# A change to a kernel

A Trainium2 kernel in raw Bass. Each change is traced through the code before it is run; then its result is given, and at the end why.

## The inputs

The reference program's inputs, by name, type and shape:

~~~text
x: float32 [3125, 256]
src: int32 [100000]
dst: int32 [100000]
edge_attr_64: float32 [100000, 64]
edge_weight: float32 [100000]
L0_gnn_W1: float32 [256, 256]
L0_gnn_att_src1: float32 [4, 64]
L0_gnn_att_dst1: float32 [4, 64]
L0_gnn_b1: float32 [256]
L0_gnn_W2: float32 [256, 256]
L0_gnn_att_src2: float32 [4, 64]
L0_gnn_att_dst2: float32 [4, 64]
L0_gnn_b2: float32 [256]
L1_gnn_Wq: float32 [256, 256]
L1_gnn_bq: float32 [256]
L1_gnn_Wk: float32 [256, 256]
L1_gnn_bk: float32 [256]
L1_gnn_Wv: float32 [256, 256]
L1_gnn_bv: float32 [256]
L2_gnn_W: float32 [320, 256]
L2_gnn_b: float32 [256]
L2_gnn_gamma: float32 [256]
L2_gnn_beta: float32 [256]
L3_gnn_W: float32 [4, 256, 64]
L3_gnn_a_self: float32 [4, 64]
L3_gnn_a_neigh: float32 [4, 64]
L3_gnn_bias: float32 [4, 64]
~~~

## The kernel

This version passes the check below. Parts that the changes do not touch are left out, as marked.

~~~python
from contextlib import ExitStack
import concourse.bass as bass
from concourse import mybir
P = 128
ALU = mybir.AluOpType
ACT = mybir.ActivationFunctionType
F32 = mybir.dt.float32
BF16 = mybir.dt.bfloat16
I32 = mybir.dt.int32
U32 = mybir.dt.uint32
AX = mybir.AxisListType
ENG = mybir.EngineType
N, D, E, DE = 3125, 256, 100000, 64
# ... lines 14 to 16 left out
STEP = 16
HALF = 8
QUAD = 4
T = -(-(E // P + 1) // STEP) * STEP
EP = T * P
U = -(-(T + NB - 1) // STEP) * STEP
# ... lines 23 to 25 left out
TURNS = U // STEP
PADNODE = NP - 1
ACCW = D + 8
TABW = D + 4
MASKW = 3 * P + 1
BUFS = 3
# ... lines 32 to 37 left out
        self.sem, self.n = sem, 0
    def up(self, instruction, by=1):
# ... lines 40 to 44 left out
def gnn_kernel(nc, x_in, src_in, dst_in, attr_in, ew_in, W1, as1, ad1, b1, W2, as2, ad2, b2, Wq, bq, Wk, bk, Wv, bv,
               L2W, L2b, L2g, L2be, L3W, L3as, L3an, L3b, out, upto=99, dumps=None):
    ctx = ExitStack()
    def sb(name, shape, dt=F32, c=ctx):
        return c.enter_context(nc.sbuf_tensor(name, shape, dt))
# ... lines 50 to 54 left out
    class Phase:
# ... lines 56 to 58 left out
        def sem(self, name):
            s = nc.alloc_semaphore(f"{name}_{taken[0]}")
            self.sems.append(s)
            return s
        def end(self):
            nc.clear_and_free_semaphores(self.sems)
            nc.all_engine_barrier()
    def copy(eng, to, of):
        return eng.tensor_scalar(to, of, 1.0, None, ALU.mult)
# ... lines 68 to 73 left out
    earlier = sb("earlier", [P, P])
# ... lines 75 to 100 left out
        ph = Phase()
# ... lines 102 to 157 left out
        ph = Phase()
# ... lines 159 to 180 left out
    def sort_by_source():
        with ExitStack() as c:
# ... lines 183 to 190 left out
            rows, made, turned, copied, saved = (ph.sem(n) for n in ("srt_rows", "srt_made", "srt_turned", "srt_copied", "srt_saved"))
            with ExitStack() as c2:
# ... lines 193 to 199 left out
                with nc.Block() as block:
                    @block.sync
                    def _(eng):
                        eng.dma_start(rec[:, :, :, :].rearrange("p c e f -> p c (e f)"),
                                      order["d"]["recs"].rearrange("(c p e) f -> p c (e f)", p=TR, e=P))\
                            .then_inc(rows, 16)
# ... lines 206 to 212 left out
                    def _(eng):
                        st = Steps(made)
                        eng.wait_ge(rows, 16)
# ... lines 216 to 241 left out
            with ExitStack() as c2:
# ... lines 243 to 249 left out
                with nc.Block() as block:
                    @block.vector
                    def _(eng):
                        eng.memset(zero[:, :], 0.0).then_inc(hot, 2)
                        with eng.Fori(0, T // STEP) as i:
                            for h in range(2):
                                hs, ts = slice(h * HALF, (h + 1) * HALF), bass.ds(i * STEP + h * HALF, HALF)
                                eng.wait_ge(summed, i * STEP + HALF * (h + 1))
# ... lines 258 to 271 left out
                    def _(eng):
                        eng.sem_inc(summed, STEP)
                        eng.wait_ge(hot, 2)
                        eng.matmul(hist[:, :], zero[:, :], zero[:, 0:NB], start=True, stop=False, skip_group_check=True)
                        with eng.Fori(0, T // STEP) as i:
                            for k in range(STEP):
                                if k % HALF == 0:
                                    eng.wait_ge(hot, i * 4 + 2 * (k // HALF) + 4)
# ... lines 280 to 293 left out
            with ExitStack() as c2:
# ... lines 295 to 310 left out
                with nc.Block() as block:
                    @block.sync
                    def _(eng):
                        with eng.Fori(0, TT) as i:
                            for h in range(2):
                                eng.wait_ge(hot, i * LOOPV + (LOOPV // 2) * (h + 1))
                                for rowbuf, rows_d in ((krow, keyrow_f), (lrow, lorow_f)):
                                    eng.dma_start(
                                        rowbuf[:, h, :],
                                        rows_d[bass.ds(i * STEP + h * HALF, HALF), :].rearrange("(o t) e -> o (t e)", o=1)
                                        .to_broadcast([P, HALF * P])).then_inc(rowin[h], 16)
                    @block.vector
                    def _(eng):
                        eng.sem_inc(hot, LOOPV)
                        with eng.Fori(0, TT) as i:
# ... lines 326 to 331 left out
                            for h in range(2):
                                eng.wait_ge(rowin[h], i * 32 + 32)
                                own(eng.tensor_scalar(lot[:, h, :], lrow[:, h, :], iota_col[:, :], None, ALU.is_equal))
                                for k in range(h * HALF, (h + 1) * HALF + 1):
# ... lines 336 to 343 left out
                                    if k > h * HALF:
                                        eng.wait_ge(picked, i * STEP + k)
                                        own(eng.scalar_tensor_tensor(
                                            out=junk2[:, (k - 1) % HALF, :], in0=got[:, (k - 1) % 2, 0:NB], scalar=1.0,
                                            in1=ohh[:, k - 1, :], op0=ALU.mult, op1=ALU.mult,
                                            accum_out=before[:, k - 1:k]), wait=(k == (h + 1) * HALF))
# ... lines 350 to 369 left out
                    def _(eng):
                        with eng.Fori(0, TT) as i:
                            for k in range(STEP):
                                eng.wait_ge(count_done, i * STEP + k + 1)
                                eng.activation(base[:, k % 2, :], hist[:, :], ACT.Copy).then_inc(base_ready, 1)
                    @block.gpsimd
                    def _(eng):
                        eng.sem_inc(sent, 2)
                        def scatter(i, h):
                            eng.wait_ge(hot, i * LOOPV + (LOOPV + (LOOPV // 2) * (h + 1)))
                            eng.sem_inc(seen, 1)
# ... lines 381 to 385 left out
                        def release(i, h):
                            for k in range(h * HALF, (h + 1) * HALF):
                                eng.wait_ge(landed[k], i * 16 + 16)
                            eng.sem_inc(sent, 1)
# ... lines 390 to 399 left out
    def units(o):
        od = order[o]
        with ExitStack() as c:
# ... lines 403 to 439 left out
            with nc.Block() as block:
# ... lines 441 to 521 left out
                def _(eng):
# ... lines 523 to 533 left out
                    eng.wait_ge(chain, marks["rows"])
# ... lines 535 to 561 left out
                def _(eng):
# ... lines 563 to 567 left out
                    eng.wait_ge(chain, marks["rows"])
# ... lines 569 to 576 left out
    def dense(tag, given, norm, mats, w_ap=None, b_aps=(), scores=None, stores=(), gathered=None, counted=None):
        M = len(mats)
        with ExitStack() as c:
            W = sb(f"dn_w_{tag}", [P, 2, M * D], F32, c)
            B = sb(f"dn_b_{tag}", [P, max(1, len(b_aps)), D], F32, c)
            V = sb(f"dn_v_{tag}", [P, 2, D], F32, c)
# ... lines 583 to 595 left out
            with nc.Block() as block:
                @block.sync
                def _(eng):
                    for dst, src in w_ap:
                        eng.dma_start(dst(W), src).then_inc(wl, 16)
                    for j, b in enumerate(b_aps):
                        eng.dma_start(B[:, j, :], flat(b).to_broadcast([P, D])).then_inc(wl, 16)
# ... lines 603 to 622 left out
                def _(eng):
                    eng.wait_ge(wl, 16 * n_w)
                    with eng.Fori(0, NB) as i:
# ... lines 626 to 630 left out
                        eng.wait_ge(outed, i * per + M)
# ... lines 632 to 637 left out
                def _(eng):
# ... lines 639 to 653 left out
                    eng.sem_inc(outed, per - (len(counted) if counted else 0))
# ... lines 655 to 662 left out
                    def finish_block(i, more):
# ... lines 664 to 674 left out
                        for m, dest in enumerate(mats):
                            if counted and m in counted:
                                heads = counted[m]
                                own(eng.tensor_tensor(
                                    dest[:, bi, 0:D + heads].rearrange("p o (h f) -> p (o h) f", h=heads)[:, :, 0:D // heads],
                                    pM[:, m, 0:D].rearrange("p (h f) -> p h f", h=heads),
                                    B[:, m, :].rearrange("p (h f) -> p h f", h=heads), ALU.add), wait=False)
# ... lines 682 to 684 left out
                            else:
                                own(copy(eng, dest[:, bi, 0:D], pM[:, m:m + 1, 0:D]), wait=bool(scores))
                        if scores:
# ... lines 688 to 690 left out
                            for j in range(2):
                                to = node_a[:, bi, D:TABW] if j == gathered else score_own[:, bi, :]
# ... lines 693 to 700 left out
        ph = Phase()
# ... lines 702 to 724 left out
    class Turn:
# ... lines 726 to 728 left out
        def plus(self, d):
            return Turn(self.i, self.k + d, self.bufs)
    class Ops:
        def __init__(self, sem, names, lead):
            self.sem, self.names, self.lead = sem, names, lead
            self.place = {n: k + 1 for k, n in enumerate(names)}
            self.k, self.behind = 0, 0
        def at(self, name, turn):
            return (turn.n + self.lead) * len(self.names) + self.place[name]
        def skip(self, *names):
            for n in names:
                assert self.names[self.k] == n, (self.names[self.k], n)
                self.k = (self.k + 1) % len(self.names)
                self.behind += 1
        def did(self, name, instruction):
            assert self.names[self.k] == name, (self.names[self.k], name)
            instruction.then_inc(self.sem, 1 + self.behind)
            self.k, self.behind = (self.k + 1) % len(self.names), 0
    def attend(tag, o, table, kind):
        od = order[o]
        H, F = 4, D // 4
        own_max = kind == "self"
        KX = 2 if own_max else 1
        C = 4 * KX
        CW = F + KX
        W = H * CW
        R = H * STEP
# ... lines 756 to 761 left out
        under = ["end", "top", "under"] + (["firsts"] if own_max else []) + ["shrink"]
        V = (["rescale", "rows0"] + scored + ["rows1", "add0", "add1", "add2", "add3", "col1", "carried", "carry",
# ... lines 764 to 766 left out
        A = (["picked", "ext0", "away1", "hot1", "ext1", "away2", "hot2", "ext2", "far_r0", "hot_r0", "away3", "hot3", "ext3", "far_r1", "hot_r1", "exp", "alphas",
              "away0", "hot0", "parts", "own"] + (["selfs"] if own_max else []))
        M = ["scores", "mm0", "mm1", "mm2", "mm3", "trip1", "mm4", "mm5", "mm6", "mm7", "trip2", "mm8", "mm9", "mm10", "mm11",
             "trip3", "spread0", "trip4", "mm12", "mm13", "mm14", "mm15", "back_turned", "spread1", "joined"]
        with ExitStack() as c:
            ring = sb(f"at_ring_{tag}", [P, BUFS * STEP, TABW], F32, c)
# ... lines 773 to 784 left out
            fwd = sb(f"at_fwd_{tag}", [R, P], F32, c)
            full = sb(f"at_full_{tag}", [R, P], F32, c)
            bwd = sb(f"at_bwd_{tag}", [R, P], F32, c)
            top = sb(f"at_max_{tag}", [R, P], F32, c)
            begin = sb(f"at_begin_{tag}", [R, 1], F32, c)
            end = sb(f"at_end_{tag}", [R, 1], F32, c)
# ... lines 791 to 796 left out
            al = sb(f"at_al_{tag}", [P, KX, H, STEP], F32, c)
            factor = sb(f"at_factor_{tag}", [P, 1, H, 1], F32, c)
            hot = sb(f"at_hot_{tag}", [P, 2, QUAD, P], F32, c)
            rows = sb(f"at_rows_{tag}", [P, 2, QUAD, H, CW], F32, c)
# ... lines 801 to 811 left out
            vec, act, mat, fed, told = (ph.sem(n) for n in ("at_vector", "at_scalar", "at_tensor", "at_fed", "at_told"))
# ... lines 813 to 827 left out
            with nc.Block() as block:
                @block.sync
                def _(eng):
# ... lines 831 to 845 left out
                    def feed_rows(t, h):
                        eng.dma_start(rows_r[:, h, :], od["relrow"][bass.ds(t.n * STEP + h * HALF, HALF), :]
                                      .rearrange("(o t) e -> o (t e)", o=1).to_broadcast([P, HALF * P])).then_inc(rows_in[h], 16)
# ... lines 849 to 858 left out
                    def step(t, first):
                        if not first:
                            eng.wait_ge(vec, v.at("shrink", t.plus(-1)))
                        feed_masks(t.plus(2))
                        if not first:
                            eng.wait_ge(act, s.at("hot3", t.plus(-1)))
                        feed_nrel(t.plus(1))
                        eng.wait_ge(mat, m.at("scores", t))
# ... lines 867 to 878 left out
                def _(eng):
                    with eng.Fori(0, LAPS) as i:
                        for k in range(BUFS):
                            t = Turn(i, k)
                            eng.wait_ge(idx_in[t.slot], t.lap * 16 + 16)
                            for q in range(STEP // QUAD):
                                eng.wait_ge(vec, v.at(f"rows{q}", t.plus(-2)))
                                eng.sem_inc(fed, 1)
# ... lines 887 to 892 left out
                def _(eng):
# ... lines 894 to 898 left out
                    eng.memset(acc2[:, 0, :, :], 0.0).then_inc(vec, len(V) - 4)
                    eng.memset(acc2[:, 1, :, :], 0.0).then_inc(vec, len(V))
                    def step(t, sums, scores, spreads):
# ... lines 902 to 910 left out
                        def add(*us):
                            for u in us:
# ... lines 913 to 915 left out
                                eng.wait_ge(mat, m.at(f"mm{u}", t))
                                done("rescale" if u < 2 else f"add{u - 2}", t)
                                to = acc2[:, u % 2, bass.ds(gs[u], 1), 0:W]
                                v.did(f"add{u}", eng.tensor_tensor(to, to, po[:, u % 4:u % 4 + 1, 0:W], ALU.add))
                        def weigh_rows(q):
                            if not sums:
                                return v.skip(f"rows{q}")
                            us = slice(q * QUAD, (q + 1) * QUAD)
                            v.did(f"rows{q}", eng.tensor_tensor(
                                rows[:, q % 2, :, :, 0:F],
                                ring[:, a.slot * STEP + q * QUAD:a.slot * STEP + (q + 1) * QUAD, 0:D]
                                .rearrange("p u (h f) -> p u h f", h=H),
                                pe[:, 0:R].rearrange("p (h u) -> p h u", h=H)[:, :, us].rearrange("p h u -> p u h")
                                .rearrange("p u (h o) -> p u h o", o=1).to_broadcast([P, QUAD, H, F]), ALU.mult))
                        if sums:
                            done("factor", a)
                            to = acc2[:, :, bass.ds(gs[0], 1), 0:W].rearrange("p a o (h f) -> p (a o) h f", h=H)
# ... lines 933 to 938 left out
                        if scores:
                            eng.wait_ge(mat, m.at("scores", t))
# ... lines 941 to 955 left out
                            v.did("fwd", eng.tensor_tensor_scan(fwd[:, :], brk, tops_in, -BIG, ALU.add, ALU.max))
# ... lines 957 to 960 left out
                        if scores:
                            eng.wait_ge(mat, m.at("trip1", t))
# ... lines 963 to 974 left out
                        if scores:
                            eng.wait_ge(mat, m.at("trip2", t))
# ... lines 977 to 986 left out
                        if scores:
                            eng.wait_ge(mat, m.at("trip3", t))
# ... lines 989 to 995 left out
                        if scores:
                            eng.wait_ge(mat, m.at("trip4", t))
                            v.did("end", copy(eng, end[:, :], col4))
                            done("end", t)
                            v.did("top", eng.tensor_tensor_scan(top[:, ::-1], brk_after, full[:, ::-1], end[:, 0:1],
                                                                ALU.add, ALU.max))
                            done("top", t)
                            v.did("under", eng.tensor_tensor(
                                less[:, 0:EX].rearrange("r (k e) -> r k e", k=KX), logits[:, 1:1 + KX, :],
                                top[:, :].rearrange("r (o e) -> r o e", o=1).to_broadcast([R, KX, P]), ALU.subtract))
# ... lines 1006 to 1009 left out
                            v.did("shrink", eng.tensor_scalar(less[:, EX:EX + 1], begin[:, :], top[:, 0:1], 0.0,
                                                              ALU.subtract, ALU.min))
# ... lines 1012 to 1016 left out
                            v.did("factor", eng.tensor_scalar(
                                factor[:, :, :, :].rearrange("p a h o -> p (a h o)"), pe[:, KX * R:KX * R + H],
                                od["notfirst"][:, bass.ds(t.n, 1)], None, ALU.max))
# ... lines 1020 to 1023 left out
                    eng.tensor_tensor(acc2[:, 0, :, 0:W], acc2[:, 0, :, 0:W], acc2[:, 1, :, 0:W], ALU.add).then_inc(vec, 1)
                    eng.wait_ge(vec, v.at("add15", Turn(LAPS - 1, 3)) + 1)
                @block.tensor
                def _(eng):
                    def step(t, sums, scores, spreads):
                        a = t.plus(-1)
                        def reduce(q):
                            for j in range(QUAD):
# ... lines 1032 to 1035 left out
                                if j == 0:
                                    eng.wait_ge(vec, v.at(f"rows{q}", t))
# ... lines 1038 to 1042 left out
                        def trip(k, after, out, of, size):
# ... lines 1044 to 1046 left out
                            eng.sem_inc(told, 1)
# ... lines 1048 to 1061 left out
                        if scores:
# ... lines 1063 to 1065 left out
                            eng.sem_inc(told, 1)
# ... lines 1067 to 1083 left out
                        if scores:
                            eng.wait_ge(act, s.at("exp", t))
                            eng.sem_inc(told, 1)
# ... lines 1087 to 1104 left out
                def _(eng):
                    done = lambda name, t: eng.wait_ge(act, s.at(name, t))
                    def step(t, sums, scores, spreads):
                        a = t.plus(-1)
                        def one_hot(q, of, free):
                            if free is not None:
                                eng.wait_ge(mat, free)
# ... lines 1112 to 1119 left out
                        def extras(q, free):
                            eng.wait_ge(mat, free)
# ... lines 1122 to 1124 left out
                        if scores:
                            for q in range(STEP // QUAD):
                                eng.wait_ge(landed[t.slot][q], t.lap * 64 + 64)
                            if sums:
                                eng.wait_ge(mat, m.at("scores", a))
# ... lines 1130 to 1134 left out
                        def hot_rows(h):
# ... lines 1136 to 1138 left out
                            if scores:
                                eng.wait_ge(mat, m.at(f"spread{h}", a))
# ... lines 1141 to 1160 left out
                        if scores:
                            eng.wait_ge(vec, v.at("shrink", t))
                            s.did("exp", eng.activation(expd[:, :], less[:, :], ACT.Exp))
                            eng.wait_ge(mat, m.at("back_turned", t))
# ... lines 1165 to 1167 left out
                            one_hot(0, t, m.at("mm11", t) if sums else None)
                        else:
                            s.skip("exp", "alphas", "away0", "hot0")
                        if spreads:
                            eng.wait_ge(mat, m.at("spread1", t))
                            s.did("parts", eng.activation(parts[:, :, :, :],
                                                          pb[:, :, :, :].rearrange("p u k c -> p k c u"), ACT.Copy))
                            eng.wait_ge(mat, m.at("joined", t))
                            s.did("own", eng.activation(logits[:, 0, :], joined[0:R, :], ACT.Copy))
                            if own_max:
                                s.did("selfs", eng.activation(logits[:, 2, :], joined[R:2 * R, :], ACT.Copy))
# ... lines 1179 to 1181 left out
            ph.end()
    def attend_dot(tag, o, table, k_tab):
        od = order[o]
        H, F = 8, D // 8
        CW = F + 1
        W = H * CW
        R = H * STEP
        BUF = 2
# ... lines 1190 to 1200 stand in the diff
        with ExitStack() as c:
            ring = sb(f"ad_ring_{tag}", [P, BUF * STEP, D + W], F32, c)
            idx = sb(f"ad_idx_{tag}", [P, BUF, STEP], U32, c)
            nrel = sb(f"ad_nrel_{tag}", [P, BUF, STEP], F32, c)
            masks = sb(f"ad_masks_{tag}", [R, BUF, P + 1], F32, c)
            totf = sb(f"ad_totf_{tag}", [1, BUF, H, STEP], F32, c)
            totb = sb(f"ad_totb_{tag}", [1, BUF, H, STEP], F32, c)
            tot_last = sb(f"ad_totl_{tag}", [1, BUF], F32, c)
            rows_r = sb(f"ad_rr_{tag}", [P, 2, HALF * P], BF16, c)
            hot_r = sb(f"ad_hr_{tag}", [P, 2, HALF * P], F32, c)
            prod = sb(f"ad_prod_{tag}", [P, QUAD, D], F32, c)
            dots = sb(f"ad_dots_{tag}", [P, H, STEP], F32, c)
            fwd = sb(f"ad_fwd_{tag}", [R, P], F32, c)
            full = sb(f"ad_full_{tag}", [R, P], F32, c)
            bwd = sb(f"ad_bwd_{tag}", [R, P], F32, c)
            top = sb(f"ad_max_{tag}", [R, P], F32, c)
            begin = sb(f"ad_begin_{tag}", [R, 1], F32, c)
            end = sb(f"ad_end_{tag}", [R, 1], F32, c)
            line_f = sb(f"ad_linef_{tag}", [1, H, STEP], F32, c)
            line_b = sb(f"ad_lineb_{tag}", [1, H, STEP], F32, c)
            run_f = sb(f"ad_runf_{tag}", [1, H, STEP], F32, c)
            run_b = sb(f"ad_runb_{tag}", [1, H, STEP], F32, c)
# ... lines 1223 to 1228 stand in the diff
            tt = ps(f"ad_tt_{tag}", [P, 512], c)
            pe = ps(f"ad_pe_{tag}", [P, R + H], c)
            logits = tt[:, 0:P]
            row1, row3 = tt[0:1, P:P + R], tt[0:1, 2 * P:2 * P + R]
            col2, col4 = tt[0:R, 2 * P + R:2 * P + R + 1], tt[0:R, 2 * P + R + 1:2 * P + R + 2]
# ... lines 1234 to 1246 stand in the diff
                step(turn(0, 0), False, True, True)
                with step.eng.Fori(0, EVEN) as i:
                    for k in range(1, BUF + 1):
                        step(turn(i, k), True, True, True)
                step(last(1), True, True, True)
                step(last(2), True, True, False)
                step(last(3), True, False, False)
            with nc.Block() as block:
                @block.sync
                def _(eng):
# ... lines 1257 to 1261 left out
                    def feed_masks(t):
# ... lines 1263 to 1265 left out
                        for w, to in ((0, totf[:, t.slot, :, 1:STEP]), (1, totb[:, t.slot, :, 0:STEP - 1])):
                            eng.dma_start(to, od["totals"][w:w + 1, bass.ds(t.n * STEP + w, STEP - 1)]
                                          .rearrange("w (o u) -> w o u", o=1).to_broadcast([1, H, STEP - 1]))\
# ... lines 1269 to 1271 left out
                    def feed_rows(t, h):
                        eng.dma_start(rows_r[:, h, :], od["relrow"][bass.ds(t.n * STEP + h * HALF, HALF), :]
                                      .rearrange("(o t) e -> o (t e)", o=1).to_broadcast([P, HALF * P])).then_inc(rows_in[h], 16)
# ... lines 1275 to 1280 left out
                    for h in range(2):
                        eng.wait_ge(act, s.at(f"hot_r{h}", turn(0, -1)))
                        feed_rows(turn(0, 1), h)
                    def step(t, first, more):
                        if not first:
                            eng.wait_ge(vec, v.at("shrink", t.plus(-1)))
                        feed_masks(t.plus(1))
                        if more:
                            eng.wait_ge(vec, v.at("dot3", t))
                            feed_idx(t.plus(2))
                            eng.wait_ge(act, s.at("hot_r0", t))
                            feed_rows(t.plus(2), 0)
                        if not first:
                            eng.wait_ge(act, s.at("hot3", t))
                        feed_nrel(t.plus(1))
                        if more:
                            eng.wait_ge(act, s.at("hot_r1", t))
                            feed_rows(t.plus(2), 1)
                    step(turn(0, 0), True, True)
                    with eng.Fori(0, EVEN) as i:
                        for k in range(1, BUF + 1):
                            step(turn(i, k), False, True)
# ... lines 1303 to 1309 stand in the diff
                            eng.sem_inc(fed, 1)
                            for u in range(q * QUAD, (q + 1) * QUAD):
                                eng.indirect_dma_start(
# ... lines 1313 to 1322 stand in the diff
                    eng.memset(totf[:, :, :, 0:1], -BIG).then_inc(vec, 1)
                    eng.memset(totb[:, :, :, STEP - 1:STEP], -BIG).then_inc(vec, 1)
                    eng.memset(line_f[:, :, 0:1], -BIG).then_inc(vec, 1)
                    eng.memset(line_b[:, :, STEP - 1:STEP], -BIG).then_inc(vec, 1)
                    eng.memset(acc2[:, 0, :, :], 0.0).then_inc(vec, 1)
                    eng.memset(acc2[:, 1, :, :], 0.0).then_inc(vec, len(V) - 5)
                    def step(t, sums, scores, spreads):
                        a = t.plus(-1)
# ... lines 1331 to 1333 left out
                        if sums:
                            _, gs = nc.values_load_multi_w_load_instructions(
                                od["gof"][0:1, bass.ds(a.n * STEP, STEP)], engines=[ENG.DVE], min_val=0, max_val=NB,
                                skip_runtime_bounds_check_because="the table is clamped to NB on the chip")
                        def add(*us):
                            for u in us:
                                if not sums:
                                    v.skip(f"add{u}")
                                    continue
                                eng.wait_ge(mat, m.at(f"mm{u}", t))
                                done("rescale" if u < 2 else f"add{u - 2}", t)
                                to = acc2[:, u % 2, bass.ds(gs[u], 1), 0:W]
                                v.did(f"add{u}", eng.tensor_tensor(to, to, po[:, u % 4:u % 4 + 1, 0:W], ALU.add))
                        def weigh_rows(q):
                            if not sums:
                                return v.skip(f"rows{q}")
                            us = slice(q * QUAD, (q + 1) * QUAD)
                            to = ring[:, a.slot * STEP + q * QUAD:a.slot * STEP + (q + 1) * QUAD, D:D + W]\
                                .rearrange("p u (h f) -> p u h f", h=H)
                            v.did(f"rows{q}", eng.tensor_tensor(
                                to, to, pe[:, 0:R].rearrange("p (h u) -> p h u", h=H)[:, :, us].rearrange("p h u -> p u h")
                                .rearrange("p u (h o) -> p u h o", o=1).to_broadcast([P, QUAD, H, CW]), ALU.mult))
                        def products(p):
# ... lines 1357 to 1363 left out
                            eng.wait_ge(mat, m.at(f"keys{p}", t))
# ... lines 1365 to 1374 left out
                        if sums:
                            eng.wait_ge(mat, m.at("back_turned", a))
                        weigh_rows(0)
# ... lines 1378 to 1380 left out
                        weigh_rows(1)
                        if sums:
                            done("factor", a)
                            to = acc2[:, :, bass.ds(gs[0], 1), 0:W].rearrange("p a o (h f) -> p (a o) h f", h=H)
                            v.did("rescale", eng.tensor_tensor(to, to, factor[:, :, :, :].to_broadcast([P, 2, H, CW]),
                                                               ALU.mult))
                        else:
                            v.skip("rescale")
                        products(2)
                        products(3)
                        dot(1)
                        add(0, 1, 2, 3)
# ... lines 1393 to 1399 stand in the diff
                        add(4)
                        if scores:
                            eng.wait_ge(mat, m.at("scores", t))
                            eng.wait_ge(masks_in[t.slot], t.lap * (16 * (H + 3)) + 16 * (H + 3))
                            v.did("fwd", eng.tensor_tensor_scan(fwd[:, :], brk, logits, -BIG, ALU.add, ALU.max))
# ... lines 1405 to 1411 stand in the diff
                            done("col1", t)
                            v.did("carried", eng.tensor_tensor_scan(line(run_f[:, :, :]), line(totf[:, t.slot, :, :]),
                                                                    line(line_f[:, :, :]), -BIG, ALU.add, ALU.max))
                            done("carried", t)
                            v.did("carry", eng.scalar_tensor_tensor(
                                out=line_f[:, :, 0], in0=run_f[:, :, STEP - 1], scalar=tot_last[:, t.slot:t.slot + 1],
# ... lines 1418 to 1421 left out
                        if scores:
                            eng.wait_ge(mat, m.at("trip2", t))
                            v.did("begin", copy(eng, begin[:, :], col2))
# ... lines 1425 to 1432 left out
                        if scores:
                            eng.wait_ge(mat, m.at("trip3", t))
                            v.did("col2", copy(eng, line_b[:, :, 0:STEP - 1], row3_h[:, :, 1:STEP]))
# ... lines 1436 to 1442 left out
                        if scores:
                            eng.wait_ge(mat, m.at("trip4", t))
                            v.did("end", copy(eng, end[:, :], col4))
                            done("end", t)
                            v.did("top", eng.tensor_tensor_scan(top[:, ::-1], brk_after, full[:, ::-1], end[:, 0:1],
                                                                ALU.add, ALU.max))
                            done("top", t)
                            v.did("under", eng.tensor_tensor(less[:, 0:P], logits, top[:, :], ALU.subtract))
                            v.did("shrink", eng.tensor_scalar(less[:, P:P + 1], begin[:, :], top[:, 0:1], 0.0,
                                                              ALU.subtract, ALU.min))
                        else:
                            v.skip("end", "top", "under", "shrink")
                        add(14, 15)
                        if scores:
                            eng.wait_ge(mat, m.at("back_turned", t))
                            v.did("factor", eng.tensor_scalar(
                                factor[:, :, :, :].rearrange("p a h o -> p (a h o)"), pe[:, R:R + H],
                                od["notfirst"][:, bass.ds(t.n, 1)], None, ALU.max))
                        else:
                            v.skip("factor")
                    step.eng = eng
                    run(step)
                    done("add15", last(3))
                    eng.tensor_tensor(acc2[:, 0, :, 0:W], acc2[:, 0, :, 0:W], acc2[:, 1, :, 0:W], ALU.add).then_inc(vec, 1)
                    eng.wait_ge(vec, v.at("add15", last(3)) + 1)
                @block.tensor
                def _(eng):
                    def step(t, sums, scores, spreads):
                        a = t.plus(-1)
                        gs = None
                        if scores:
                            _, gs = nc.values_load_multi_w_load_instructions(
                                od["gof"][0:1, bass.ds(t.n * STEP, STEP)], engines=[ENG.PE], min_val=0, max_val=NB,
                                skip_runtime_bounds_check_because="the table is clamped to NB on the chip")
                        def keys(p):
# ... lines 1478 to 1483 left out
                            elif sums:
                                eng.wait_ge(vec, v.at(f"prod{p + 6}", a))
                            for u in range(2 * p, 2 * p + 2):
                                mm = eng.matmul(pk[:, p % 2, (u % 2) * D:(u % 2 + 1) * D],
                                                hot_r[:, u // HALF, (u % HALF) * P:(u % HALF + 1) * P],
                                                k_tab[:, bass.ds(gs[u], 1), 0:D].rearrange("p o d -> p (o d)"),
                                                start=True, stop=True)
                            m.did(f"keys{p}", mm)
                        def reduce(*us):
                            for u in us:
                                if not sums:
                                    m.skip(f"mm{u}")
# ... lines 1496 to 1502 stand in the diff
                                                           ring[:, a.slot * STEP + u, D:D + W],
                                                           start=True, stop=True))
                        def trip(k, after, out, of, size):
                            if not scores:
                                return m.skip(f"trip{k}")
                            eng.wait_ge(vec, v.at(after, t))
                            eng.sem_inc(told, 1)
# ... lines 1510 to 1516 left out
                        if scores:
                            eng.wait_ge(vec, v.at("dot3", t))
                            eng.sem_inc(told, 1)
# ... lines 1520 to 1522 left out
                        trip(1, "fwd", row1, fwd[:, P - 1:P], R)
# ... lines 1524 to 1530 left out
                        if scores:
                            eng.wait_ge(act, s.at("exp", t))
                            eng.sem_inc(told, 1)
# ... lines 1534 to 1538 left out
                    eng.sem_inc(mat, len(M))
# ... lines 1540 to 1542 left out
                def _(eng):
                    done = lambda name, t: eng.wait_ge(act, s.at(name, t))
                    def step(t, sums, scores, spreads):
                        a = t.plus(-1)
                        def one_hot(q, of, free):
                            if free is not None:
                                eng.wait_ge(mat, free)
# ... lines 1550 to 1557 left out
                        def hot_rows(h):
# ... lines 1559 to 1561 left out
                            if scores:
                                eng.wait_ge(mat, m.at(f"keys{4 * h + 3}", t))
# ... lines 1564 to 1567 left out
                        if sums:
# ... lines 1569 to 1572 left out
                        hot_rows(0)
                        if sums:
                            one_hot(3, a, m.at("mm7", t))
                        else:
                            s.skip("away3", "hot3")
                        hot_rows(1)
# ... lines 1579 to 1588 stand in the diff
            ph.end()
    def load_columns(o):
        od = order[o]
        ph = Phase()
        loaded = ph.sem("col_loaded")
        with nc.Block() as block:
# ... lines 1595 to 1599 left out
        ph.end()
    def load_nodes():
        ph = Phase()
# ... lines 1603 to 1619 left out
    def adder(eng, i, n, per, vec, gs, own, sums, out_ps, width, wait_mm):
        last = {0: -1, 1: 0}
        def add(q):
            for j in range(QUAD):
                wait_mm(q * QUAD + j)
                eng.wait_ge(vec, i * per + (per + last[j % 2]))
                g = bass.ds(gs[q * QUAD + j], 1)
                to = sums[j % 2][:, g, 0:width]
# ... lines 1628 to 1630 left out
    def join_sums(eng, vec, per, sums, width):
        eng.wait_ge(vec, (TURNS + 1) * per)
        eng.tensor_tensor(sums[0][:, :, 0:width], sums[0][:, :, 0:width], sums[1][:, :, 0:width], ALU.add).then_inc(vec, 1)
        eng.wait_ge(vec, (TURNS + 1) * per + 1)
    def aggregate_edges(tag, o, table, we_ap):
# ... lines 1636 to 1638 left out
        with ExitStack() as c:
            ring = sb(f"ae_ring_{tag}", [P, STEP, D], F32, c)
# ... lines 1641 to 1647 left out
            sums = (acc, acc_odd)
# ... lines 1649 to 1652 left out
            seen, fed = ph.sem("ae_seen"), ph.sem("ae_fed")
            told, warmed = ph.sem("ae_told"), ph.sem("ae_warmed")
# ... lines 1655 to 1658 left out
            with nc.Block() as block:
                @block.gpsimd
                def _(eng):
                    with eng.Fori(0, TURNS) as i:
                        for q in range(STEP // QUAD):
                            eng.wait_ge(copied, i * (STEP // QUAD) + q + 1)
                            eng.sem_inc(fed, 1)
# ... lines 1666 to 1684 left out
                def _(eng):
                    eng.activation(msg[:, 0, 0, 0:1], eps[:, :], ACT.Silu).then_inc(warmed, 1)
                    eng.wait_ge(warmed, 1)
                    def feed(i, q):
                        eng.sem_inc(seen, 1)
                        eng.activation(idx[:, q * QUAD:(q + 1) * QUAD], od["oth_sb"][:, bass.ds(i * STEP + q * QUAD, QUAD)],
                                       ACT.Copy).then_inc(copied, 1)
# ... lines 1692 to 1755 left out
                def _(eng):
                    eng.wait_ge(wl, 16)
                    eng.sem_inc(turned, 4)
                    def turn(i, q):
                        eng.wait_ge(featin[q], i * 64 + 64)
                        eng.sem_inc(told, 1)
                        for j in range(QUAD):
                            mm = eng.transpose(pT[0:DE, q % 2, j * P:(j + 1) * P], feat[:, q * QUAD + j, :], ident[:, :])
                        mm.then_inc(turned, 1)
# ... lines 1765 to 1798 left out
    def finish(tag, kind, vecs=(), guard=0.0):
        H = 8 if kind == "dot_add" else 4
        F = D // H
        with ExitStack() as c:
            B = sb(f"fi_b_{tag}", [P, max(1, len(vecs)), D], F32, c)
# ... lines 1804 to 1813 left out
            with nc.Block() as block:
                @block.sync
                def _(eng):
                    for j, v in enumerate(vecs):
                        eng.dma_start(B[:, j, :], v.to_broadcast([P, D])).then_inc(loaded, 16)
                @block.vector
                def _(eng):
                    st = Steps(chain)
                    own = lambda ins: st.own(eng, ins)
                    A = acc[:, 0:NB, 0:D]
# ... lines 1824 to 1827 left out
                    if kind in ("gat", "gat_add"):
                        Ah = acc[:, 0:NB, 0:H * (F + 2)].rearrange("p b (h f) -> p b h f", h=H)
                        sums, selfs, Ah = Ah[:, :, :, F], Ah[:, :, :, F + 1], Ah[:, :, :, 0:F]
                    elif kind in ("dot_add", "relu_add"):
                        Ah = acc[:, 0:NB, 0:H * (F + 1)].rearrange("p b (h f) -> p b h f", h=H)
                        sums, Ah = Ah[:, :, :, F], Ah[:, :, :, 0:F]
# ... lines 1834 to 1881 left out
        ph = Phase()
# ... lines 1883 to 1910 left out
    for tag, W, vs, vd, b, norm, kind in (("0a", W1, as1, ad1, b1, True, "gat"), ("0b", W2, as2, ad2, b2, False, "gat_add")):
# ... lines 1912 to 1958 left out
~~~

## The check

Each version is built for the chip and then run in the instruction-level simulator with its race detector on. The run must end, and the outputs must be finite and agree with the reference within bounds. A version can fail by a data race, a semaphore race, a deadlock, NaN or inf, wrong values, a read of memory that it has not written, or a refusal by the build. The simulator fills memory that was never written with NaN and refuses most reads of bytes that still belong to an earlier tile.

## Change 1, to the kernel above

~~~diff
--- before.py
+++ after.py
@@ -1190,11 +1190,12 @@
         PAIRS = STEP // 2
         EVEN = TURNS // BUF - 1
         V = ["rows0", "prod0", "prod1", "dot0", "rows1", "rescale", "prod2", "prod3", "dot1", "add0", "add1", "add2", "add3",
-             "prod4", "prod5", "dot2", "rows2", "prod6", "prod7", "dot3", "add4", "fwd", "add5", "add6", "add7", "rows3",
+             "prod4", "prod5", "dot2", "prod6", "prod7", "dot3", "add4", "fwd", "add5", "add6", "add7",
              "col1", "carried", "carry", "add8", "add9", "begin", "full", "bwd", "add10", "add11", "col2", "back",
              "add12", "add13", "end", "top", "under", "shrink", "add14", "add15", "factor"]
         A = ["away1", "hot1", "away2", "hot2", "far_r0", "hot_r0", "away3", "hot3", "far_r1", "hot_r1", "exp",
-             "away0", "hot0"]
+             "weights", "away0", "hot0"]
+        B = ["rows2", "rows3"]
         M = ["keys0", "keys1", "mm0", "mm1", "mm2", "mm3", "keys2", "keys3", "keys4", "keys5", "keys6", "keys7",
              "mm4", "mm5", "mm6", "mm7", "scores", "trip1", "mm8", "mm9", "trip2", "mm10", "mm11", "trip3", "mm12", "mm13",
              "trip4", "mm14", "mm15", "back_turned"]
@@ -1223,6 +1224,7 @@
             less = sb(f"ad_less_{tag}", [R, P + 1], F32, c)
             expd = sb(f"ad_exp_{tag}", [R, P + 1], F32, c)
             factor = sb(f"ad_factor_{tag}", [P, 1, H, 1], F32, c)
+            al = sb(f"ad_al_{tag}", [P, H, HALF], F32, c)
             hot = sb(f"ad_hot_{tag}", [P, 2, QUAD, P], F32, c)
             po = ps(f"ad_po_{tag}", [P, 4, 512], c)
             pk = ps(f"ad_pk_{tag}", [P, 2, 512], c)
@@ -1234,13 +1236,14 @@
             row1_h, row3_h = (r.rearrange("o (h u) -> o h u", h=H) for r in (row1, row3))
             line = lambda ap: ap.rearrange("o h u -> o (h u)")
             ph = Phase()
-            vec, act, mat, fed, told = (ph.sem(n) for n in ("ad_vector", "ad_scalar", "ad_tensor", "ad_fed", "ad_told"))
+            vec, act, mat, wtd, fed, told = (
+                ph.sem(n) for n in ("ad_vector", "ad_scalar", "ad_tensor", "ad_weighted", "ad_fed", "ad_told"))
             landed = [[ph.sem(f"ad_landed{b}_{q}") for q in range(4)] for b in range(BUF)]
             idx_in = [ph.sem(f"ad_idx_in{b}") for b in range(BUF)]
             nrel_in = [ph.sem(f"ad_nrel_in{b}") for b in range(BUF)]
             masks_in = [ph.sem(f"ad_masks_in{b}") for b in range(BUF)]
             rows_in = [ph.sem(f"ad_rows_in{h}") for h in range(2)]
-            v, s, m = Ops(vec, V, 1), Ops(act, A, 1), Ops(mat, M, 1)
+            v, s, m, g = Ops(vec, V, 1), Ops(act, A, 1), Ops(mat, M, 1), Ops(wtd, B, 0)
             turn = lambda i, k: Turn(i, k, BUF)
             last = lambda k: Turn(EVEN, k, BUF)
             def run(step):
@@ -1303,7 +1306,15 @@
                     step(last(1), False, False)
                 @block.gpsimd
                 def _(eng):
-                    def gather(t):
+                    def weigh_rows(q, t):
+                        if q == 2:
+                            eng.wait_ge(act, s.at("weights", t.plus(-1)))
+                        u = t.plus(-1).slot * STEP + q * QUAD
+                        to = ring[:, u:u + QUAD, D:D + W].rearrange("p u (h f) -> p u h f", h=H)
+                        g.did(f"rows{q}", eng.tensor_tensor(
+                            to, to, al[:, :, (q - 2) * QUAD:(q - 1) * QUAD].rearrange("p h u -> p u h")
+                            .rearrange("p u (h o) -> p u h o", o=1).to_broadcast([P, QUAD, H, CW]), ALU.mult))
+                    def gather(t, more=True):
                         eng.wait_ge(idx_in[t.slot], t.lap * 16 + 16)
                         for q in range(STEP // QUAD):
                             eng.wait_ge(mat, m.at(f"mm{q * QUAD + QUAD - 1}", t.plus(-1)))
@@ -1313,10 +1324,22 @@
                                     out=ring[:, t.slot * STEP + u, :], out_offset=None, in_=table,
                                     in_offset=bass.IndirectOffsetOnAxis(ap=idx[:, t.slot, u:u + 1], axis=0))\
                                     .then_inc(landed[t.slot][q], 16)
-                    with eng.Fori(0, TURNS // BUF) as i:
+                            if q == 0 and more:
+                                weigh_rows(3, t.plus(-1))
+                    g.skip("rows2", "rows3")
+                    eng.sem_inc(wtd, 2)
+                    g.behind = 0
+                    gather(turn(0, 0), False)
+                    gather(turn(0, 1), False)
+                    with eng.Fori(0, TURNS // BUF - 1) as i:
                         for k in range(BUF):
-                            gather(turn(i, k))
-                    gather(turn(TURNS // BUF, 0))
+                            weigh_rows(2, turn(i, k + 1))
+                            gather(turn(i, k + 2))
+                    weigh_rows(2, last(1))
+                    gather(last(2))
+                    for k in (2, 3):
+                        for q in (2, 3):
+                            weigh_rows(q, last(k))
                 @block.vector
                 def _(eng):
                     done = lambda name, t: eng.wait_ge(vec, v.at(name, t))
@@ -1393,7 +1416,6 @@
                         products(4)
                         products(5)
                         dot(2)
-                        weigh_rows(2)
                         products(6)
                         products(7)
                         dot(3)
@@ -1405,7 +1427,6 @@
                         else:
                             v.skip("fwd")
                         add(5, 6, 7)
-                        weigh_rows(3)
                         if scores:
                             eng.wait_ge(mat, m.at("trip1", t))
                             v.did("col1", copy(eng, line_f[:, :, 1:STEP], row1_h[:, :, 0:STEP - 1]))
@@ -1496,7 +1517,10 @@
                                     continue
                                 q, j = divmod(u, QUAD)
                                 if j == 0:
-                                    eng.wait_ge(vec, v.at(f"rows{q}", t))
+                                    if q < 2:
+                                        eng.wait_ge(vec, v.at(f"rows{q}", t))
+                                    else:
+                                        eng.wait_ge(wtd, g.at(f"rows{q}", t))
                                     eng.wait_ge(act, s.at(f"hot{q}", t if q else a))
                                 eng.wait_ge(vec, v.at(f"add{u - 4}", t) if u >= 4 else v.at(f"add{u + 12}", a))
                                 m.did(f"mm{u}", eng.matmul(po[:, u % 4, 0:W], hot[:, q % 2, j, :],
@@ -1579,10 +1603,15 @@
                         if scores:
                             eng.wait_ge(vec, v.at("shrink", t))
                             s.did("exp", eng.activation(expd[:, :], less[:, :], ACT.Exp, scale=float(F) ** -0.5))
+                            eng.wait_ge(mat, m.at("back_turned", t))
+                            if sums:
+                                eng.wait_ge(wtd, g.at("rows3", t))
+                            s.did("weights", eng.activation(
+                                al[:, :, :], pe[:, 0:R].rearrange("p (h u) -> p h u", h=H)[:, :, HALF:STEP], ACT.Copy))
                             eng.wait_ge(nrel_in[t.slot], t.lap * 16 + 16)
                             one_hot(0, t, m.at("mm11", t) if sums else None)
                         else:
-                            s.skip("exp", "away0", "hot0")
+                            s.skip("exp", "weights", "away0", "hot0")
                     step.eng = eng
                     step(turn(0, -1), False, False, True)
                     run(step)
~~~

### Trace

1. The hunks in order.
- Lists: `rows2` and `rows3` leave V. `weights` enters A after `exp`. A new list B is `["rows2", "rows3"]`.
- SBUF: new `al` [P, 8, 8] F32, 256 bytes per partition.
- Semaphore `wtd`, with `g = Ops(wtd, B, 0)`.
- Pool: `weigh_rows(q, t)` on `ring[..., D:D+W]` and `al`. The gather loop is peeled and re-indexed.
- Vector: the two `weigh_rows` calls go.
- Tensor: `mm8` and `mm12` wait on `wtd`.
- Scalar: `weights` copies `pe` columns u = 8..15 into `al`, and the skip list is extended.

2. Sizes. T = 784. If NB = 25 (3125/128 rounded up), U = 816, TURNS = 51, TURNS//BUF = 25 and EVEN = 24. `run` makes steps 0, then 1..48, then 49, 50 and 51. Step 0 has no sums and step 51 has no scores. The weighted sums therefore belong to steps 1..51.

3. Trip count on Pool. `gather` covers 0 and 1, then `turn(i, k + 2)` for i = 0..23 gives 2..49, then `last(2)` gives 50: 51 gathers, as before. `rows2` runs for `turn(i, k + 1)` = 1..48, then 49, then 50 and 51. `rows3` runs inside `gather(t)` for t-1: 1..48 and 49, then 50 and 51 at the tail. The traced order alternates rows2, rows3, so the assertion in `did` holds, including across the Fori body.

4. Values of `wtd`. `g.skip` leaves k = 0 and behind = 2; `sem_inc(wtd, 2)` pays these and `g.behind = 0` clears them. With lead 0, `g.at("rows2", 1)` = 3 and `rows3` = 4. The first two `did`s raise 2 to 3 and 4. Step 30 gives 61 and 62; step 51 gives 103 and 104. Only Pool increments it, and every waiter wants 3 or more, so the initial 2 satisfies none of them.

5. Do the other counters still match? V follows the code: dot2, prod6, prod7, dot3, add4, fwd, add5..7, col1. The memsets add 5 + (len(V) - 5) = len(V). `s.skip("exp", "weights", "away0", "hot0")` matches the end of A, and the scores branch issues exp, weights, away0, hot0 in that order. All other waits on `vec`, `act` and `mat` are computed from the lists.

6. Are the weights the right ones, and ready? Step t weighs edges a = t-1. `weigh_rows(2, t)` waits for `weights` at t-1, which follows `back_turned` at t-1. At t = 1 that is step 0, which scores. At t = 51 it is step 50, which scores too. q = 2 reads `al` columns 0:4 (u = 8..11), q = 3 reads 4:8 (u = 12..15). `rows3` has no wait of its own, but it stands behind `rows2` in the Pool queue, and no new `weights` can intervene before it is done.

7. Can ACT overwrite `al` too early? `weights` at t waits for `g.at("rows3", t)` = 2t+2, a count that includes both Pool reads of the older values. Step 0 has no reader. This write-after-read is closed.

8. Ring bytes. Slot a was filled by a gather; does Pool know it landed? The removed Vector calls held no landed wait. Pool's `weights` wait comes after `back_turned`, `exp`, `shrink`, the scores matmul and `wait_ge(vec, v.at("dot3", t))`. The landed wait in `products` is among the lines left out. The old rows2 and rows3 relied on earlier Vector work of the same kind, and the new chain includes dot3 of that very turn. Products read 0:D while Pool writes D:D+W, so these do not overlap either.

9. Can a gather overwrite rows not yet weighed? Inside `gather(t)` the slot equals that of t-2, and `weigh_rows(3, t-1)` addresses the same slot, rows 12..15. At that point only q = 0 has been issued, to rows 0..3. q = 2 waits for mm11 at t-1, which follows `wtd` for rows2; q = 3 waits for mm15, which follows rows3. Each overwrite follows its matmul.

10. Deadlock, first trips. `gather(1)` q = 3 waits for mm15 at step 0. That is a skipped name, paid by `back_turned` of step 0, which needs only gather 0. Pool then does rows2 of step 1 once `weights` of step 0 is done. `gather(2)` q = 0 waits for mm3 of step 1, which needs Vector rows0, hot0 and keys from gather 1, all issued. Then rows3 of step 1 runs. q = 1 waits for mm7, q = 2 for mm11 (rows2 issued), q = 3 for mm15 (rows3 issued). Nothing in step 1 needs gather 2.

11. Deadlock at the new ACT wait. `weights` at t blocks `hot0` at t until `back_turned` at t. PE gets there after `exp` at t and mm15 at t. mm15 needs hot3 at t, which is earlier in A, and rows3. `hot0` at t serves mm0 of t+1. No cycle appears. In the tail, `gather(50)` carries rows3 of 49; rows2 of 50 then waits for weights of 49, and rows2 of 51 for weights of 50, which waits for rows3 of 50, already issued before it.

12. `pe` overwrite. PE writes `pe` again behind `wait_ge(act, s.at("exp", t))`. That count includes `weights` of t-1, and `exp` waits for `shrink` of t, after Vector rows0, rows1 and factor of t-1. Both readers are covered.

13. PSUM bank. `weights` on ACT and `factor`, or rows0 of the next step, on DVE both read the `pe` bank after `back_turned`, with nothing between them. The Trainium skill's PSUM page says that even two reads by different engines collide in one bank and quadrant. Does the check count that? In `attend`, ACT waits for `back_turned` before `alphas`, and Vector reads `pe` for `factor` in the same stretch. The `alphas` operand is left out, but the sibling `al` there plainly suggests `pe`. That version passes, so the checker probably does not report read against read. This remains a residual risk, not a closed hazard on silicon.

14. Legality. Pool's tensor_tensor touches only `ring` and `al`, both SBUF; GpSimd cannot touch PSUM, and the copy to `al` exists for this. Shapes are [P, 4, 8, 33] on both sides with a zero-step broadcast, the form Vector used. All are fp32. ACT reads [P, 8, 8] from PSUM and writes [P, 8, 8] to SBUF. Growth is 256 bytes and one semaphore per phase.

15. PE at mm8: `wtd`, `act` and `vec` waits precede the j = 0 matmul; mm9..mm11 follow in queue order. The data reaches PE through Pool's completion increment.

16. Weighing. No count, slot or overwrite fails. The riskiest access is the in-place Pool multiply of the ring, closed by `eng.wait_ge(wtd, g.at(f"rows{q}", t))` ahead of the matmul and the mm wait ahead of each gather. The only open doubt is the read-read sharing of the `pe` bank. The expected result is a pass.

Verdict before the run: it passes the check (chance of passing: 85 in 100).

### Result

The version failed with a data race.

~~~text
PsumBankConflict: PSUM bank conflict (core 0): DVE READ(ad_pe_1) and the earlier Activation READ(ad_pe_1) both use PSUM bank 7, partitions 0-31, and nothing orders them: the earlier instruction is Activation instruction #4340 and engine DVE is only synchronized with Activation instructions through #4339.
Prior Instruction I-14907 : ACT Activation wait:S[ad_tensor_18]>=60 out=[dt.float32@ad_al_1_set:[[64, 128], [1, 64]]] in=[dt.float32@ad_pe_1_set+8:[[136, 128], [16, 8], [1, 8]], 0, 1, 0] func=ActivationFunctionType.Copy  update:S[ad_scalar_18]++1
Current Instruction I-12065 : DVE TensorScalarPtr out=[dt.float32@ad_factor_1_set:[[8, 128], [1, 8]]] in=[dt.float32@ad_pe_1_set+128:[[136, 128], [1, 8]], dt.float32@notfirst_d_set:[[56, 128], [1, 1]]] op0=AluOpType.max reverse0=False op1=AluOpType.bypass reverse1=False apply_transpose=False is_tensor_scalar_addr=False is_scalar_tensor_tensor=False is_tensor_tensor_scan=False negate_second_output=False  update:S[ad_vector_18]+=3
~~~

## Trying a fix

Step 13 found it: the prior `weights` (#4340, `ad_tensor_18>=60`) is step 0's, as is the current `factor` (`ad_vector_18` += 3); both read bank 7. DVE, synchronized only through #4339, must wait for `weights` before `factor`, which also covers the next `rows0` and `rows1`.

~~~diff
--- before.py
+++ after.py
@@ -1477,4 +1477,5 @@
                         if scores:
                             eng.wait_ge(mat, m.at("back_turned", t))
+                            eng.wait_ge(act, s.at("weights", t))
                             v.did("factor", eng.tensor_scalar(
                                 factor[:, :, :, :].rearrange("p a h o -> p (a h o)"), pe[:, R:R + H],
~~~

The wait puts `factor` and the next step's Vector reads of `pe` after `weights`; `shrink` already orders them before the next `weights`. The risk is a cycle, but `weights` needs `shrink`, `back_turned` and `rows3`, and `rows3` stands behind `mm3`. None needs `factor` of that step. No count changes. What remains is a fault in the Pool ring accesses that this early stop hid. Chance of passing: 87 in 100.

The patched version passed the check.

The pass confirms that the added wait orders the readers of `pe`; the patched version was not run on a chip. It cures the fault and keeps the Pool weighing. Given up: `factor` no longer overlaps `weights`, and from step 1 on it also stands behind Pool's `rows3`. "`rows3` stands behind `mm3`" fails for steps 50 and 51: those calls follow `gather(last(2))`. The run showed no hidden ring fault.

## Why change 1 failed

The rule comes from the message and the PSUM page: two engines may not use one bank and quadrant at once, reads included and disjoint columns included. Before the change, Vector alone read `pe` in the printed lines, after Tensor's turn. The page reports that such a pair of reads raises `PSUM_COLLISION`; when the two overlap on a chip, a reader can get wrong values, a smaller share of them where the reads are small.

The trace in hindsight. Step 13 went wrong. It found the exact pair "with nothing between them" and stated the rule. It then argued that "the checker probably does not report read against read", because a sibling in `attend` "plainly suggests" the same pattern. The body of that `alphas` operand and the lines before `factor` there are not printed, so no unordered pair was established. An unseen sibling was set against a rule that names reads explicitly.

The printed code was enough: no printed Vector wait in the failing version names `s.at("weights", t)`, and the patched version adds exactly that one.

Step 16 then called this "The only open doubt" and forecast a pass. Step 12 covers Tensor's later write of `pe` and does not order the two readers. Step 10 also names "keys from gather 1", but the printed `keys` matmul reads `hot_r` and `k_tab`, not `ring`; that slip does not touch the fault. The counts in steps 2 to 4 and the reuse arguments in steps 7 and 9 hold on recount.

To carry over. When a change gives a second engine an access to a PSUM tile, read or write, list every access of the other engines to that bank and quadrant, reads at disjoint columns included, and require that a wait, a chain of waits or a draining barrier orders each pair. Two waits on the same producer count order neither reader against the other.
